# A change to a kernel

A Trainium2 kernel in raw Bass for eight cores. Each change is traced through the code before it is run; then its result is given, and at the end why.

## The inputs

From the reference program:

~~~python
kernel_name = 'mk_macaron_d1_jaxref_2048_83812c'
def setup_inputs(seed: int = 0):
    np.random.seed(seed)
    _w = jnp.asarray
    def _L0_attn_setup():
        import jax, jax.numpy as jnp
        import numpy as np
        import math
        HIDDEN = 2048
        NUM_HEADS = 16
        NUM_KV_HEADS = 4
        HEAD_DIM = 128
        GROUPS = NUM_HEADS // NUM_KV_HEADS
        BATCH = 1
        SEQ = 4096
        THETA = 10000.0
        def _rope(x):
            seq = x.shape[2]
            freqs = 1.0 / THETA ** (jnp.arange(0, HEAD_DIM, 2, dtype=jnp.float32) / HEAD_DIM)
            angles = jnp.arange(seq, dtype=jnp.float32)[:, None] * freqs[None, :]
            cos = jnp.cos(angles)[None, None]
            sin = jnp.sin(angles)[None, None]
            x1 = x[..., 0::2]
            x2 = x[..., 1::2]
            rot = jnp.stack([x1 * cos - x2 * sin, x1 * sin + x2 * cos], axis=-1)
            return rot.reshape(x.shape)
        key = jax.random.key(seed)
        kx, kq, kk, kv, ko = jax.random.split(key, 5)
        scale = 0.02
        x = jax.random.normal(kx, (BATCH, SEQ, HIDDEN), dtype=jnp.float32)
        Wq = jax.random.normal(kq, (NUM_HEADS * HEAD_DIM, HIDDEN), dtype=jnp.float32) * scale
        Wk = jax.random.normal(kk, (NUM_KV_HEADS * HEAD_DIM, HIDDEN), dtype=jnp.float32) * scale
        Wv = jax.random.normal(kv, (NUM_KV_HEADS * HEAD_DIM, HIDDEN), dtype=jnp.float32) * scale
        Wo = jax.random.normal(ko, (HIDDEN, NUM_HEADS * HEAD_DIM), dtype=jnp.float32) * scale
        return {'x': x, 'Wq': Wq, 'Wk': Wk, 'Wv': Wv, 'Wo': Wo}
    _L0_attn_in = _L0_attn_setup()
    def _L0_ffn_setup():
        import jax, jax.numpy as jnp
        import numpy as np
        EPS = 1e-08
        def _quantize(w):
            gamma = jnp.mean(jnp.abs(w))
            return jnp.clip(jnp.round(w / (gamma + EPS)), -1.0, 1.0)
        def _bitlinear(x, w):
            return jnp.matmul(x, _quantize(w).T)
        key = jax.random.key(seed)
        k1, k2, k3, k4 = jax.random.split(key, 4)
        d, h = (2048, 5632)
        x = jax.random.normal(k1, (4, 2048, d), dtype=jnp.float32)
        w1 = jax.random.normal(k2, (h, d), dtype=jnp.float32)
        w2 = jax.random.normal(k3, (h, d), dtype=jnp.float32)
        w3 = jax.random.normal(k4, (d, h), dtype=jnp.float32)
        return {'x': x, 'w1': w1, 'w2': w2, 'w3': w3}
    _L0_ffn_in = _L0_ffn_setup()
    _d = {
        "L0_attn_x": _L0_attn_in["x"],
        "L0_attn_Wq": _L0_attn_in["Wq"],
        "L0_attn_Wk": _L0_attn_in["Wk"],
        "L0_attn_Wv": _L0_attn_in["Wv"],
        "L0_attn_Wo": _L0_attn_in["Wo"],
        "L0_ffn_w1": _L0_ffn_in["w1"],
        "L0_ffn_w2": _L0_ffn_in["w2"],
        "L0_ffn_w3": _L0_ffn_in["w3"],
    }
    _x0 = _d["L0_attn_x"]
    _d["L0_attn_x"] = jax.random.normal(jax.random.fold_in(jax.random.key(seed), 1), (8, 2048, 2048), dtype=_x0.dtype)
    del _x0
    return _d
~~~

## The kernel

This version passes the check below. Parts that the changes do not touch are left out, as marked.

~~~python
import math
import numpy as np
import ml_dtypes
from collections import namedtuple
import concourse.bass as bass
import concourse.mybir as mybir
from concourse.bass_utils import run_bass_kernel_spmd
F32 = mybir.dt.float32
BF16 = mybir.dt.bfloat16
F8 = mybir.dt.float8e4
F16 = mybir.dt.float16
AF = mybir.ActivationFunctionType
ALU = mybir.AluOpType
AX = mybir.AxisListType
BF = ml_dtypes.bfloat16
P = 128
NEG = 1.0e30
NCORES = 8
S, D, F, HD, NKV = 2048, 2048, 5632, 128, 4
THETA = 1e4
TT = 512
NH = D // HD
KVD = NKV * HD
GROUPS = NH // NKV
DC = D // P
FC = F // P
KC = KVD // P
T128 = S // P
NTT = S // TT
TSUB = TT // P
NW = F * D
INVSQ = 1.0 / math.sqrt(HD)
FG = FC // 4
NSTEP = NTT * NH * TSUB
NSLOT = NSTEP + 4 + D // 512 * TSUB
LN2, LN3 = 16, 32
PRODUCTS = (("11", "11"), ("S2", "T2"), ("12", "21"), ("S3", "T3"), ("S1", "T1"), ("22", "T4"), ("S4", "22"))
NI = FC // 2
NP, NV, NA = 2 * len(PRODUCTS), 18, 6
NJ = NTT // 2
NB = NTT // 2
T1 = T128 // 2
NDB = D // 512
EPS = 1e-5
Job = namedtuple("Job", "kind m i slot load")
Up = namedtuple("Up", "bs bs3 wu wum wc wcm us u2 u3 ud sg pair0 s_wu s_wc s_tc s_fu s_fa s_fv")
def ws_jobs():
    pts = {}
    def add(key, kind, m, i, load=True):
        pts.setdefault(key, []).append((kind, m, i, load))
    for i in list(range(9, FC)) + list(range(9)):
        add(("G", 0, 0), "g", 0, i)
    for i in range(4):
        add(("G", 0, 1), "q", 0, i, False)
    g2, g3, q3 = list(range(6, FC)) + list(range(6)), list(range(FC)), list(range(FC))
    for g in range(FG):
        for tt in range(NB):
            for k in range(2):
                i = (g + 1) * 4 + 2 * tt + k
                if g < FG - 1:
                    add(("A", g, tt), "q", 0, i, i >= 9)
                elif tt == 1:
                    add(("A", g, tt), "q", 1, 2 * k, False)
                    add(("A", g, tt), "q", 1, 2 * k + 1, False)
            for _ in range(3 if g < 2 and tt == 0 else 2):
                if g2 and (g, tt) < (FG - 1, 1):
                    add(("A", g, tt), "g", 1, g2.pop(0))
    for g in range(FG):
        for tt in range(NB):
            for k in range(2):
                i = (g + 1) * 4 + 2 * tt + k
                if g < FG - 1:
                    add(("B", g, tt), "q", 1, i, i >= 6)
            if g < 10 and g % 5 < 4 and tt == 1 or g == FG - 1:
                add(("B", g, tt), "g", 2, g3.pop(0))
    for i in range(7):
        for _ in range(5):
            if g3:
                add(("U", i, 0), "g", 2, g3.pop(0))
# ... lines 80 to 87 stand in the diff
            if cast:
                n, r = cast.pop(0)
                add(("C", p, fg), "c", n, r)
    assert not (g2 or g3 or q3 or cast)
    out, nxt, held = {}, 0, {}
    for key, js in pts.items():
        for kind, m, i, load in js:
            if load:
                lo, hi = {"G": (0, 9), "A": (0, 9), "B": (0, 7), "U": (0, 7), "C": (5, 8 if kind == "c" else 9)}[key[0]]
                if not lo <= nxt < hi:
                    nxt = lo
                slot = nxt
                nxt += 1
                held[slot] = (m, i)
            else:
                slot = [s for s in held if held[s] == (m, i)][0]
            out.setdefault(key, []).append(Job(kind, m, i, slot, load))
    return out
def attention_slots():
    slots = {}
    def put(n, *item):
        slots.setdefault(n, []).append(item)
    def project(items, first, step):
        for i, it in enumerate(items):
            n = int(first + i * step)
            put(n, *it)
            if it[0] in "KQ":
                put(n + 1, "T", *it)
    def kvq(t):
        return ([("V", t, u) for u in range(TSUB)] + [("K", t, k) for k in range(KC)]
                + [("Q", t, h) for h in range(NH)])
    def norm(n, L):
        put(n, "LA", L)
        put(n + 1, "LB", L)
        put(n + 3, "LT", L)
    last = None
    for it in kvq(0):
        put(-1, *it)
        if last is not None and last[0] in "KQ":
            put(-1, "T", *last)
        last = it
    put(-1, "T", *last)
    for t in range(NTT):
        s0 = t * NH * TSUB
        o = [("O", t - 1, db, u) for db in range(NDB) for u in range(TSUB)] if t else []
        if t < NTT - 1:
            for u in range(TSUB):
                norm(s0 + (3 * u if t == 0 else 2 + 6 * u), LN2 + (t + 1) * TSUB + u)
            project(o, s0 + 5, 1.25)
            if t == 0:
                project(kvq(1), s0 + 14, 2)
            else:
                project(kvq(t + 1), s0 + 25, 1.5)
        else:
            for u in range(TSUB):
                norm(s0 + 4 + 5 * u, LN3 + u)
                norm(s0 + 40 + 6 * u, LN3 + TSUB + u)
            project(o, s0 + 5, 2.5)
    for u in range(TSUB):
        put(NSTEP + 5 + 2 * u, "B", u)
    put(NSTEP + 15, "S", 0)
    for db in range(NDB):
        for u in range(TSUB):
            put(NSTEP + 4 + db * TSUB + u, "O", NTT - 1, db, u)
    return slots
def build_program():
    nc = bass.Bass("TRN2", target_bir_lowering=False)
    def dram_in(name, shape, dt=F32):
        return nc.dram_tensor(name, shape, dt, kind="ExternalInput").ap()
    x_in = dram_in("x", [S, D])
    src = {"wq": dram_in("wq", [DC, P, D]), "wk": dram_in("wk", [KC, P, D]), "wv": dram_in("wv", [KC, P, D]),
           "wo": dram_in("wo", [DC, P, D]), 0: dram_in("w1", [FC, P, D]), 1: dram_in("w2", [FC, P, D]),
           2: dram_in("w3", [FC, P, D])}
    cid = dram_in("cid", [P, P], BF16)
    ctm = dram_in("ctm", [P, P], BF16)
    cpm = dram_in("cpm", [P, P], BF16)
    cropec = dram_in("cropec", [P, S])
    cropes = dram_in("cropes", [P, S])
    cones = dram_in("cones", [P, P])
    ceps = dram_in("ceps", [P, 1])
    y_out = nc.dram_tensor("y", [S, D], F32, kind="ExternalOutput").ap()
    X4 = x_in.rearrange("(b p) d -> p b d", p=P)
    Y4 = y_out.rearrange("(b p) d -> p b d", p=P)
# ... lines 171 to 176 left out
    wqd = [dram_tmp("Qw%d" % (m + 1), [FC, P, D], F8) for m in range(3)]
    sigd = dram_tmp("Dsig", [NTT * FG, P, 4 * TT], BF16)
    hidd = dram_tmp("Dhid", [NTT * FG, P, 4 * TT], BF16)
# ... lines 180 to 200 left out
    W3K = [at("W3K%d" % i, 16 + 8 * i, 4 * D, F8) for i in range(6)]
# ... lines 202 to 273 left out
    nth, load_no, before = {}, {}, {}
# ... lines 275 to 278 left out
        before[j] = in_slot[j.slot]
# ... lines 280 to 318 left out
    s_w3k = sems("s_w3keep", 6)
# ... lines 320 to 350 left out
    F1 = up_buffers("a", BS1, (148, 0), (156, 8), 16, 204, 1)
# ... lines 352 to 354 left out
    NIT = NB * FC
    NPASS = NTT * NDB
# ... lines 357 to 391 left out
    for n in range(-1, NSLOT):
# ... lines 393 to 403 left out
        for it in items(n):
# ... lines 405 to 408 left out
            elif it[0] in "KVQTO":
# ... lines 410 to 414 left out
                elif it[0] == "T":
                    g_read.append((s_sin, kq_no[it[1:]] + 1))
                elif it[0] == "V":
# ... lines 418 to 458 left out
    def ln_dst(L, b):
# ... lines 460 to 462 left out
        if L < LN2:
            part = (("11", "21"), ("T3", "22"))[(L - T1) // TSUB][b]
            return F1.bs3[part][:, :, u * 128:(u + 1) * 128]
# ... lines 466 to 504 left out
                if before[j] is not None:
                    wait_job_done(e, before[j])
                e.dma_start(out=WS[j.slot][:, :], in_=src[j.m][j.i, :, :]).then_inc(s_ws[j.slot], 16)
    def sync_x(e, t):
        if t >= 4:
            e.wait_ge(s_lnn, t - 3)
        e.dma_start(out=XIN[t % 4][:, :], in_=x_in[t * P:(t + 1) * P, :]).then_inc(s_x[t % 4], 16)
    def sync_x1(e, t):
        if t == T1:
            wait_job_done(e, last_job(7, "GAB"))
        else:
            e.wait_ge(s_lnn, t)
        e.dma_start(out=XN1[:, :], in_=x_in[t * P:(t + 1) * P, :]).then_inc(s_x1, 16)
    def sync_sigload(e, n):
        sl = (n + 2) % 4
        if n < 4:
            e.wait_ge(s_sst[sl], stores_in_slot(NB * FG, 4, sl))
            e.wait_ge(s_sst[n], 16)
        else:
            e.wait_ge(s_hst[sl], 16 * (n // 4))
        e.dma_start(out=SIG[sl][:, :], in_=sigd[n, :, :]).then_inc(s_sld[sl], 16)
    def sync_hidload(e, tt, fg):
        n = fg * NTT + tt
        if tt > 0:
            e.wait_ge(s_dn, (4 * tt - 1) * FG + fg + 1)
        e.dma_start(out=HID[:, fg * 4 * TT:(fg + 1) * 4 * TT], in_=hidd[n, :, :]).then_inc(s_hld[fg], 16)
    def sync_xn(e, L):
        tt = L % 16 // TSUB
        for c in range(4 * tt, 4 * tt + 4):
            if L < LN3:
                e.wait_ge(s_r1[c % 3], 16 * (c // 3 + 1))
            else:
                e.wait_ge(s_r2[c % 2], 16 * (c // 2 + 1))
        if L > LN2:
            e.wait_ge(s_lnn, L)
        row = L % 16 * P
        e.dma_start(out=xn_of(L)[:, :], in_=(r1d if L < LN3 else r2d)[row:row + P, :]).then_inc(s_xn, 16)
    def sync_wa(e, k):
        w = wa_use[k]
        if k >= 8:
            e.wait_ge(s_f, wa_last[wa_use[k - 8]] + 1)
        e.dma_start(out=WA[k % 8][:, :], in_=qd_t[w[0]][w[1], :, :]).then_inc(s_wa[k % 8], 16)
    def sync_rope(e, t):
        if t > 0:
            e.wait_ge(s_cos, t * (KC + NH))
            e.wait_ge(s_sin, t * (KC + NH))
        e.dma_start(out=ROPE[:, 0:TT], in_=cropec[:, t * TT:(t + 1) * TT]).then_inc(s_rope, 16)
        e.dma_start(out=ROPE[:, TT:2 * TT], in_=cropes[:, t * TT:(t + 1) * TT]).then_inc(s_rope, 16)
    def wait_w3_dumped(e, i):
        e.wait_ge(s_qd[i % 8], 16 * (i // 8 + 1))
    def sync_w3(e, r):
        i = W3_RING[r % len(W3_RING)]
        if r >= 8:
            e.wait_ge(s_dn, w3_ring_step(r - 8) + 1)
        if r < len(W3_RING):
            wait_w3_dumped(e, i)
        e.dma_start(out=WR[r % 8][:, :], in_=wqd[2][i, :, :]).then_inc(s_w3[r % 8], 16)
    def prog_sync(e):
        for d, s_ in consts:
            e.dma_start(out=d[:, :], in_=s_[:, :]).then_inc(s_const, 16)
        sync_x(e, 0)
        sync_x(e, 1)
        for k, j in enumerate(jobs_at("G", 0, 0)):
            if before[j] is not None:
                e.wait_ge(s_g, nth[before[j]])
            e.dma_start(out=WS[j.slot][:, :], in_=src[0][j.i, :, :]).then_inc(s_ws[j.slot], 16)
            if k in (0, 1):
                sync_x(e, k + 2)
            if k - 11 in LN1_AT and LN1_AT.index(k - 11) + 4 < T1:
                sync_x(e, LN1_AT.index(k - 11) + 4)
        for g in range(FG):
            for tt in range(NB):
                sync_ws(e, "A", g, tt)
        for n in range(2):
            sync_sigload(e, n)
        for n in range(2):
            sync_ws(e, "B", 0, n)
        for n in range(NB * FG):
            if n + 2 < NB * FG:
                sync_ws(e, "B", (n + 2) // NB, n % NB)
# ... lines 585 to 592 stand in the diff
            wait_job_done(e, last_job(sl, "GABU"))
        for k in range(4):
            e.wait_ge(s_hst[k], stores_in_slot(NB * FG, 4, (k - 2) % 4))
        for fg in range(4):
            sync_hidload(e, 0, fg)
        for i in range(W3_UP - 8, W3_UP):
            wait_w3_dumped(e, i)
        for r in range(8):
            sync_w3(e, r)
        for fg in range(4, FG):
            sync_hidload(e, 0, fg)
        e.wait_ge(F1.s_fu, NP * NI)
        e.wait_ge(F1.s_fv, NV * NI)
        for k in range(4):
            e.wait_ge(s_hst1[k], 2 * stores_in_slot(NI, 4, k))
        for p in range(NPASS):
            tt, db = divmod(p, NDB)
            for fg in range(FG):
                L = p * FG + fg
# ... lines 612 to 622 stand in the diff
                if fg == 2:
                    if p >= 3:
                        e.wait_ge(s_r1[p % 3], 16 * (p // 3))
                    e.dma_start(out=XR[p % 3][:, :].rearrange("p (b d) -> p b d", b=TSUB),
                                in_=X4[:, tt * TSUB:(tt + 1) * TSUB, db * 512:(db + 1) * 512]).then_inc(s_xr[p % 3], 16)
                if p in LN2_AT and fg == 0:
                    sync_xn(e, LN2 + LN2_AT.index(p))
            if p == NPASS - 2:
                for i in range(2):
                    e.wait_ge(s_cd[i], 16 * NCAST // 2)
                for k in range(4):
                    sync_wa(e, k)
        e.wait_ge(s_dn, NPASS * FG)
        sync_rope(e, 0)
        k = 4
        for n in range(-1, NSLOT):
            while k < len(wa_use) and wa_issue[k] <= n:
                sync_wa(e, k)
                k += 1
            for it in (items(0) + items(1) if n < 0 else items(n + 2)):
                if it[0] == "LA":
                    sync_xn(e, it[1])
            if n >= 0 and n % 64 == 4 and n // 64 < NTT - 1:
                sync_rope(e, n // 64 + 1)
            if n == NSTEP + 4:
                sync_wu(e, F2, 0)
                sync_wu(e, F2, 1)
        for j in range(NJ):
            for i in range(2, NI):
                sync_wu(e, F2, j * NI + i)
                if i == NI - 2:
                    for L in range(len(W3R)):
                        sync_w3b(e, j * ND + L)
            for l in range(ND):
                if l >= len(W3R):
                    sync_w3b(e, j * ND + l)
                if l % FG == 2:
                    sync_yr(e, j, l // FG)
                if j == 0 and l >= LN_STEP and l % LN_STEP == 0 and l // LN_STEP <= n_late:
                    sync_xn(e, LN3 + n_late + l // LN_STEP - 1)
                if j == 0 and l in (70, 78):
                    sync_wu(e, F2, NI + (l - 70) // 8)
    def sync_wu(e, F, n):
        j, i = divmod(n, NI)
        if n >= 2:
            e.wait_ge(F.s_fu, NP * (n - 1))
        elif F is F2:
            e.wait_ge(s_pt, blk0[NSTEP])
            e.wait_ge(s_kr, NTT * (KC + NH))
        elif n == 0:
            e.wait_ge(s_lnn, T128)
        else:
            e.wait_ge(s_up, 2 * NIT)
        if n == NI + 1:
            e.wait_ge(s_lntr, 2 * (LN3 + 2 * n_late))
        for m in range(2):
            if F is F1:
                for ft in (2 * i, 2 * i + 1):
                    G = ft // 4 + FG * m
                    e.wait_ge(s_wd[G % 2 * 4 + ft % 4], 16 * (G // 2 + 1))
            e.dma_start(out=F.wu[n % 2][:, m * 2 * D:(m + 1) * 2 * D].rearrange("p (c d) -> p c d", c=2),
                        in_=wqd[m][2 * i:2 * i + 2, :, :].rearrange("c p d -> p c d")).then_inc(F.s_wu[n % 2], 16)
    def sync_w3b(e, L):
        if L == 0:
            e.wait_ge(s_lntr, 2 * (LN3 + n_late))
            for k in range(2):
                e.wait_ge(s_r2[k], 16 * NPASS // 2)
        if L >= len(W3R):
            e.wait_ge(s_fd, L - len(W3R) + 1)
        e.dma_start(out=W3R[L % len(W3R)][:, :], in_=wqd[2][L % FC, :, :]).then_inc(s_w3b[L % len(W3R)], 16)
    def sync_yr(e, j, lp):
        p = j * NJ * NDB + lp
        if lp < 3:
            e.wait_ge(F2.s_fu, NP * NI * (j + 1))
            e.wait_ge(F2.s_fa, NA * NI * (j + 1))
            e.wait_ge(F2.s_fv, NV * NI * (j + 1))
        if p >= 3:
            e.wait_ge(s_ys[p % 3], 16 * (p // 3))
        tt, db = divmod(p, NDB)
        e.dma_start(out=YR[p % 3][:, :].rearrange("p (b d) -> p b d", b=TSUB),
                    in_=R24[:, tt * TSUB:(tt + 1) * TSUB, db * 512:(db + 1) * 512]).then_inc(s_yr[p % 3], 16)
    def pool_dumps(e, ph, a, b):
        for j in jobs_at(ph, a, b):
            if j.kind == "q":
                e.wait_ge(s_q, nth[j])
                if j.m < 2:
                    sl = (j.i // 4 + FG * j.m) % 2 * 4 + j.i % 4
                    e.dma_start(out=wqd[j.m][j.i, :, :], in_=WR[sl][:, :]).then_inc(s_wd[sl], 16)
                else:
                    e.dma_start(out=wqd[2][j.i, :, :], in_=w3_stage(j.i)[:, :]).then_inc(s_qd[j.i % 8], 16)
            elif j.kind == "c":
                k = nth[j] - 1
                e.wait_ge(s_c, k + 1)
                e.dma_start(out=qd_t[j.m][j.i, :, :], in_=CO[k % 2][:, :]).then_inc(s_cd[k % 2], 16)
    def pool_res(e, t, db):
        c = t * NDB + db
        if c >= 2:
            e.wait_ge(s_r2[c % 2], 16 * (c // 2))
        e.dma_start(out=RES[c % 2][:, :].rearrange("p (b d) -> p b d", b=TSUB),
                    in_=R14[:, t * TSUB:(t + 1) * TSUB, db * 512:(db + 1) * 512]).then_inc(s_res[c % 2], 16)
    def pool_r2(e, t, db):
        c = t * NDB + db
        e.wait_ge(s_ores, TSUB * (c + 1))
        e.dma_start(out=R24[:, t * TSUB:(t + 1) * TSUB, db * 512:(db + 1) * 512],
                    in_=RES[c % 2][:, :].rearrange("p (b d) -> p b d", b=TSUB)).then_inc(s_r2[c % 2], 16)
    def pool_norm(e, m):
        e.wait_ge(s_rc, m + 1)
        for b, (k0, rn) in enumerate(nblocks(m)):
            e.tensor_scalar(out=PP[m % 3][:, k0 * 128:(k0 + rn) * 128], in0=PP[m % 3][:, k0 * 128:(k0 + rn) * 128],
                            scalar1=rs2[:, m % 2:m % 2 + 1], scalar2=1.0,
                            op0=ALU.mult, op1=ALU.mult).then_inc(s_nrm, 1)
    def pool_cos(e, it):
        i = kq_no[it]
        e.wait_ge(s_rope, 32 * (it[1] + 1))
        e.wait_ge(s_kqev, i + 1)
        if i >= 2:
            e.wait_ge(s_kr, i - 1)
        e.tensor_tensor(out=SC1[i % 2][:, :], in0=KST[i % 2][:, :], in1=ROPE[:, 0:TT], op=ALU.mult).then_inc(s_cos, 1)
    def pool_add(e, it):
        i = kq_no[it]
        if it[0] == "K":
            dst = AK[:, it[2] * S + it[1] * TT:it[2] * S + (it[1] + 1) * TT]
        else:
            dst = AQO[it[1] % 2][:, it[2] * TT:(it[2] + 1) * TT]
        e.wait_ge(s_cos, i + 1)
        e.wait_ge(s_sin, i + 1)
        e.tensor_tensor(out=dst, in0=SC1[i % 2][:, :], in1=SC2[i % 2][:, :], op=ALU.add).then_inc(s_kr, 1)
    def prog_pool(e):
        pool_dumps(e, "G", 0, 1)
        for n in range(NB * FG):
            e.wait_ge(s_sig, 4 * (n + 1))
            e.dma_start(out=sigd[n, :, :], in_=SIG[n % 4][:, :]).then_inc(s_sst[n % 4], 16)
            pool_dumps(e, "A", n // NB, n % NB)
# ... lines 756 to 764 stand in the diff
            pool_dumps(e, "U", n, 0)
            e.wait_ge(F1.s_fv, NV * (n + 1))
            for b in range(NB):
                e.dma_start(out=hidd[n // 2 * NTT + NB + b, :, n % 2 * 2 * TT:(n % 2 + 1) * 2 * TT],
                            in_=HIDST[n % 4][:, b * 2 * TT:(b + 1) * 2 * TT]).then_inc(s_hst1[n % 4], 16)
        for p in range(NPASS):
            for fg in range(FG):
                pool_dumps(e, "C", p, fg)
            e.wait_ge(s_cev, 4 * (p + 1))
            tt, db = divmod(p, NDB)
            e.dma_start(out=R14[:, tt * TSUB:(tt + 1) * TSUB, db * 512:(db + 1) * 512],
                        in_=XR[p % 3][:, :].rearrange("p (b d) -> p b d", b=TSUB)).then_inc(s_r1[p % 3], 16)
        for n in range(-1, NSLOT):
            if n == 0:
                for i in range(3):
                    e.wait_ge(s_r1[i], stores_in_slot(NPASS, 3, i))
            if 0 <= n - 1 < NSTEP:
                pool_norm(e, n - 1)
            for it in items(n):
                if it[0] in "KQ":
                    pool_cos(e, it)
                elif it[0] == "T":
                    pool_add(e, it[1:])
            if n == 0:
                pool_res(e, 0, 0)
                pool_res(e, 0, 1)
            for it in items(n - 2):
                if it[0] == "O" and it[3] == TSUB - 1:
                    pool_r2(e, it[1], it[2])
            for it in items(n - 4):
                if it[0] == "O" and it[3] == TSUB - 1:
                    c = it[1] * NDB + it[2] + 2
                    if c < NPASS:
                        pool_res(e, c // NDB, c % NDB)
            for it in items(n):
                if it[0] == "S":
                    pool_sums(e, F2, it[1])
        pool_r2(e, NTT - 1, NDB - 1)
        for j in range(NJ):
            for i in range(1, NI):
                pool_sums(e, F2, j * NI + i)
            for lp in range(NJ * NDB):
                p = j * NJ * NDB + lp
                if j == 0 and lp == NJ * NDB - 1:
                    pool_sums(e, F2, NI)
                tt, db = divmod(p, NDB)
                e.wait_ge(s_fy, 4 * (p + 1))
                e.dma_start(out=Y4[:, tt * TSUB:(tt + 1) * TSUB, db * 512:(db + 1) * 512],
                            in_=YR[p % 3][:, :].rearrange("p (b d) -> p b d", b=TSUB)).then_inc(s_ys[p % 3], 16)
        for i in range(3):
            e.wait_ge(s_ys[i], stores_in_slot(NPASS, 3, i))
    def pool_sums(e, F, n):
        w, c, s = F.wum[n % 2], F.wcm[n % 2], F.s_wc
        a11, a12, a21, a22 = (w[:, :, FACT[k]:FACT[k] + 1024] for k in ("11", "12", "21", "22"))
        if n >= 2:
            e.wait_ge(F.s_fu, NP * (n - 1))
        elif F is F2:
            e.wait_ge(s_exp, NSTEP)
        elif n == 0:
            e.wait_ge(s_lntr, 2 * T128)
        if n == NI:
            e.wait_ge(s_ys[0], 16 * 3)
        if n == NI + 1:
            e.wait_ge(s_ys[2], 16 * 2)
        e.wait_ge(F.s_wu[n % 2], 32 * (n // 2 + 1))
        e.tensor_tensor(out=c[:, 0, :, :], in0=a21, in1=a22, op=ALU.add, saturate=False).then_inc(s, 1)
        e.wait_ge(s, 4 * n + 1)
        e.tensor_tensor(out=c[:, 1, :, :], in0=c[:, 0, :, :], in1=a11, op=ALU.subtract,
                        saturate=False).then_inc(s, 1)
        e.tensor_tensor(out=c[:, 2, :, :], in0=a11, in1=a21, op=ALU.subtract, saturate=False).then_inc(s, 1)
        e.wait_ge(s, 4 * n + 2)
        e.tensor_tensor(out=c[:, 3, :, :], in0=a12, in1=c[:, 1, :, :], op=ALU.subtract,
                        saturate=False).then_inc(s, 1)
    def pe_ln2(e, L, stg):
        e.wait_ge(s_lnn, L + 1)
        for b in range(2):
            if L == T1:
                e.wait_ge(s_thr, 4)
            if L > 0:
                e.wait_ge(s_lnev, 2 * (L - 1) + b + 1)
# ... lines 845 to 854 left out
    def pe_up(e, G, tt):
        for fi in range(4):
            i = (G * NB + tt) * 4 + fi
# ... lines 858 to 864 left out
            elif i >= 6:
                e.wait_ge(s_sig, i - 5)
            w = WR[G % 2 * 4 + fi]
            for k in range(DC):
                mm = e.matmul(BANK[i % 6], w[:, k * 128:(k + 1) * 128],
                              HT[:, (k * NB + tt) * TT:(k * NB + tt + 1) * TT], start=(k == 0), stop=(k == DC - 1))
# ... lines 871 to 969 left out
    def prog_pe(e):
# ... lines 971 to 975 left out
        for n in range(NB * FG):
            pe_up(e, n // NB, n % NB)
        for n in range(NB * FG):
            pe_up(e, FG + n // NB, n % NB)
# ... lines 980 to 983 left out
        for n in range(NI):
            if n == 9:
                pe_thr(e, 2)
            pe_step(e, F1, 0, n)
        for p in range(NPASS):
            tt, db = divmod(p, NDB)
            bk = pair_banks(2 * p) + pair_banks(2 * p + 1)
            for fg in range(FG):
# ... lines 992 to 998 left out
                else:
                    c = L % FC - 8
                    e.wait_ge(s_w3k[c // 4], 16)
                    w = W3K[c // 4][:, c % 4 * D:(c % 4 + 1) * D]
                hs = [(0, 1), (2, 3)] if fg == 0 else [(0, 1, 2, 3)]
                for us in hs:
                    if fg == 0:
                        q = 2 * p + us[0] // 2
                        if q < 3:
                            e.wait_ge(F1.s_fv, NV * NI - NV + (13, 16, 11)[q])
# ... lines 1009 to 1020 left out
        for n in range(-1, NSLOT):
# ... lines 1022 to 1027 left out
            for it in items(n):
                if it[0] == "LT":
                    pe_lnt(e, it[1])
                elif it[0] == "K" or it[0] == "Q":
                    pe_kq(e, it)
                elif it[0] == "T":
                    pe_perm(e, it)
                elif it[0] == "V":
                    pe_v(e, it)
                elif it[0] == "O":
# ... lines 1038 to 1070 left out
    def pair_read(F, r, w):
        if r < 0 and F is F1:
            return s_hid, NIT + 2 * r + w + 1
        if r < 0:
            return (s_scev, chunk0[NSTEP]) if r < -1 else (s_ores, NTT * DC)
# ... lines 1076 to 1153 left out
    def act_jobs(e, ph, a, b):
        for j in jobs_at(ph, a, b):
            if j.kind == "g":
                act_gamma(e, j)
            elif j.kind == "c":
# ... lines 1159 to 1169 left out
    def prog_act(e):
# ... lines 1171 to 1180 left out
        for n in range(NB * FG):
# ... lines 1182 to 1190 left out
            act_jobs(e, "A", n // NB, n % NB)
        for n in range(NB * FG):
# ... lines 1193 to 1195 left out
            act_jobs(e, "B", n // NB, n % NB)
        for n in range(NI):
            if n == 9:
                act_thr(e, 2)
            act_up(e, F1, 0, n)
        for p in range(NPASS):
            for fg in range(FG):
                act_jobs(e, "C", p, fg)
# ... lines 1204 to 1207 left out
        for n in range(-1, NSLOT):
# ... lines 1209 to 1217 left out
            for it in items(n):
                if it[0] == "LA":
                    act_sqrt(e, it[1])
                elif it[0] == "LT":
                    act_lnt(e, it[1])
                elif it[0] == "K" or it[0] == "Q":
                    act_kq(e, it)
                elif it[0] == "V":
# ... lines 1226 to 1233 left out
    def act_up(e, F, j, n):
        a = up_pair(F, n, 0)
        todo = list(jobs_at("U", n, 0)) if F is F1 else []
        assert len(todo) <= 5
        def one_job():
            if todo and todo[0].kind == "g":
                act_gamma(e, todo.pop(0))
# ... lines 1241 to 1282 left out
    def dve_xsums(e, F, j, u):
        b = {k: F.bs3[k][:, :, u * 128:(u + 1) * 128] for k in F.bs3}
        if F is F1:
# ... lines 1286 to 1296 left out
    def dve_up(e, F, j, n):
# ... lines 1298 to 1300 left out
        todo = [k for k in jobs_at("U", n, 0) if k.kind == "q"] if F is F1 else []
        def add(acc, q, w, out, done=0):
            if done:
                e.wait_ge(F.s_fv, v0 + done)
            e.wait_ge(F.s_fu, f0 + 2 * q + w + 1)
            e.tensor_tensor(out=out[w][:, :], in0=acc[w][:, :], in1=up_pair(F, n, q)[w],
                            op=ALU.add).then_inc(F.s_fv, 1)
        def hidden(sig, x2, half, block, done):
            if F is F1:
# ... lines 1310 to 1319 left out
        for w in range(2):
            e.wait_ge(F.s_fa, a0 + w + 1)
            add(us, 1, w, u2)
        for w in range(2):
            add(us, 2, w, us, 1 + w)
        for w in range(2):
            add(u2, 3, w, u3)
        hidden(0, us, 0, 0, 4)
        dve_quantise_these(e, todo[0:1])
        for w in range(2):
            add(u3, 4, w, ud, 5 + w)
            add(u2, 4, w, u2)
        dve_quantise_these(e, todo[1:2])
        for w in range(2):
            add(u3, 5, w, u3, 8 + 2 * w)
        hidden(1, ud, 1, 1, 10)
        dve_quantise_these(e, todo[2:3])
        for w in range(2):
            add(u2, 6, w, u2, 9 + 2 * w)
# ... lines 1339 to 1350 left out
    def dve_thr(e, m):
        e.wait_ge(s_g, g_end[m])
        e.tensor_reduce(out=G3[:, m:m + 1], in_=GP[:, m * FC:(m + 1) * FC], axis=AX.X,
                        op=ALU.add).then_inc(s_gred, 1)
    def dve_quantise(e, ph, a, b):
        dve_quantise_these(e, [j for j in jobs_at(ph, a, b) if j.kind == "q"])
    def dve_quantise_these(e, todo):
        for j in todo:
# ... lines 1359 to 1361 left out
            if j.m < 2:
# ... lines 1363 to 1365 left out
                if G >= 2:
                    e.wait_ge(s_up, ((G - 2) * NB + NB - 1) * 4 + j.i % 4 + 1)
                    e.wait_ge(s_wd[sl], 16 * (G // 2))
            else:
# ... lines 1370 to 1372 left out
                elif j.i < 8:
                    e.wait_ge(s_up, 2 * NIT)
                    e.wait_ge(s_wd[j.i], 16 * 11)
                elif j.i < W3_UP:
# ... lines 1377 to 1385 left out
    def dve_scores(e, n):
        t, h, u, klen = step(n)
        for c in range(t + 1):
# ... lines 1389 to 1393 left out
            elif n >= 2:
# ... lines 1395 to 1419 left out
    def dve_o(e, it):
# ... lines 1421 to 1425 left out
        e.scalar_tensor_tensor(out=RES[c % 2][:, u * 512:(u + 1) * 512], in0=g_bank(it), scalar=1.0,
                               in1=RES[c % 2][:, u * 512:(u + 1) * 512],
                               op0=ALU.mult, op1=ALU.add).then_inc(s_ores, 1)
    def prog_dve(e):
# ... lines 1430 to 1433 left out
        for n in range(NB * FG):
            if n == NB * FG - 1:
                dve_thr(e, 1)
            dve_quantise(e, "A", n // NB, n % NB)
        for n in range(NB * FG):
# ... lines 1439 to 1446 left out
            dve_quantise(e, "B", n // NB, n % NB)
            if n in LN1_B:
                dve_ln_x1(e, T1 + LN1_B.index(n))
            for u in sum_at(n):
                dve_xsums(e, F1, 0, u)
        for n in range(NI):
            if n == 8:
                dve_thr(e, 2)
            if n < 4:
                e.wait_ge(s_hst[n], stores_in_slot(NB * FG, 4, (n - 2) % 4))
            else:
                e.wait_ge(s_hst1[n % 4], 32 * (n // 4))
            dve_up(e, F1, 0, n)
        for p in range(NPASS):
            tt, db = divmod(p, NDB)
            for fg in range(FG):
                dve_quantise(e, "C", p, fg)
# ... lines 1464 to 1469 left out
            for u in range(TSUB):
                e.scalar_tensor_tensor(out=XR[p % 3][:, u * 512:(u + 1) * 512], in0=bk[u], scalar=0.5,
                                       in1=XR[p % 3][:, u * 512:(u + 1) * 512],
                                       op0=ALU.mult, op1=ALU.add).then_inc(s_cev, 1)
        for n in range(-1, NSLOT):
# ... lines 1475 to 1483 left out
            for it in items(n):
                if it[0] == "LA":
                    dve_la(e, it[1])
                elif it[0] == "LB":
                    dve_lb(e, it[1])
                elif it[0] == "T":
                    dve_sin(e, it)
                elif it[0] == "O":
                    dve_o(e, it)
                elif it[0] == "B":
                    dve_xsums(e, F2, 0, it[1])
        for j in range(NJ):
# ... lines 1496 to 1500 left out
            for lp in range(NJ * NDB):
# ... lines 1502 to 1513 left out
                for u in range(TSUB):
                    e.scalar_tensor_tensor(out=YR[p % 3][:, u * 512:(u + 1) * 512], in0=bk[u], scalar=0.5,
                                           in1=YR[p % 3][:, u * 512:(u + 1) * 512],
                                           op0=ALU.mult, op1=ALU.add).then_inc(s_fy, 1)
# ... lines 1518 to 1582 left out
~~~

## The check

Each version is built for the chip and then run in the instruction-level simulator with its race detector on. The run must end, and the outputs must be finite and agree with the reference within bounds. A version can fail by a data race, a semaphore race, a deadlock, NaN or inf, wrong values, a read of memory that it has not written, or a refusal by the build. The simulator fills memory that was never written with NaN and refuses most reads of bytes that still belong to an earlier tile.

## Change 1, to the kernel above

~~~diff
--- before.py
+++ after.py
@@ -80,8 +80,9 @@
     for i in range(9, 21):
         for _ in range(3):
             add(("U", i, 0), "q", 2, q3.pop(0))
-    for fg in range(8):
-        add(("C", 0, fg), "q", 2, q3.pop(0))
+    for p in range(2):
+        for fg in range(1, FG, 3):
+            add(("C", p, fg), "q", 2, q3.pop(0))
     cast = [(n, r) for n, c in (("wk", KC), ("wv", KC), ("wq", DC), ("wo", DC)) for r in range(c)]
     for p in range(1, 4 * NTT):
         for fg in range(7, FG) if p == 1 else range(0, FG, 3):
@@ -585,8 +586,11 @@
                 sync_sigload(e, n + 2)
             if n + 2 in LN1_B:
                 sync_x1(e, T1 + LN1_B.index(n + 2))
+            if n == NB * FG - 4:
+                sync_wu(e, F1, 0)
         for i in range(NI):
-            sync_wu(e, F1, i)
+            if i > 0:
+                sync_wu(e, F1, i)
             sync_ws(e, "U", i, 0)
         e.wait_ge(s_g, NG)
         for sl in range(7):
@@ -612,11 +616,11 @@
                 i = db * FG + fg
                 if L >= 8 and i in W3_RING:
                     sync_w3(e, w3_ring_no(L))
-                elif tt == 0 and i % 4 == 0 and i >= 8:
-                    for c in range(i, i + 4):
+                if L % 4 == 0 and L < 24:
+                    for c in range(L + 8, L + 12):
                         wait_w3_dumped(e, c)
-                    e.dma_start(out=W3K[i // 4 - 2][:, :].rearrange("p (c d) -> p c d", c=4),
-                                in_=wqd[2][i:i + 4, :, :].rearrange("c p d -> p c d")).then_inc(s_w3k[i // 4 - 2], 16)
+                    e.dma_start(out=W3K[L // 4][:, :].rearrange("p (c d) -> p c d", c=4),
+                                in_=wqd[2][L + 8:L + 12, :, :].rearrange("c p d -> p c d")).then_inc(s_w3k[L // 4], 16)
                 if tt > 0 and db == 0:
                     sync_hidload(e, tt, fg)
                 sync_ws(e, "C", p, fg)
@@ -756,9 +760,10 @@
         for n in range(NB * FG):
             e.wait_ge(s_hid, 4 * (n + 1))
             g, tt = divmod(n, NB)
+            if n == NB * FG - 2:
+                pool_sums(e, F1, 0)
             e.dma_start(out=hidd[g * NTT + tt, :, :], in_=SIG[(n + 2) % 4][:, :]).then_inc(s_hst[(n + 2) % 4], 16)
             pool_dumps(e, "B", g, tt)
-        pool_sums(e, F1, 0)
         for n in range(NI):
             if n + 1 < NI:
                 pool_sums(e, F1, n + 1)
~~~

### Trace

1. The hunks, in diff order, with FC=44, FG=11, NB=2, NI=22, NPASS=16, TSUB=4.
 - `ws_jobs`: the last eight w3 quantise jobs move from `("C",0,0..7)` to `("C",p,fg)` with p=0,1 and fg=1,4,7,10. This touches the key order of `pts`, WS slots 5..8, and s_ws/s_q/s_qd through `nth` and `before`.
 - `prog_sync`, B loop: `sync_wu(e, F1, 0)` moves to n=18. It touches F1.wu[0], s_lnn, s_wd and F1.s_wu[0].
 - `prog_sync`, U loop: i=0 is skipped there.
 - `prog_sync`, pass loop: W3K loads go from i=8,12,..,28 to L=0,4,..,20 and become an `if`. They touch W3K[0..5], s_qd and s_w3k.
 - `prog_pool`: `pool_sums(e, F1, 0)` moves from after the B loop to n=20, before that trip's hidd store. It touches F1.wcm[0], s_lntr, F1.s_wu, F1.s_wc and s_hst.

2. Count of the w3 jobs. `for i in range(9, 21)` with three pops takes q3 items 0..35. `range(1, FG, 3)` is 1,4,7,10, so two passes take 36..43. All 44 are consumed, and the `assert not (g2 or g3 or q3 or cast)` clause for q3 holds. Casts number 4+4+16+16=40; p=1 takes four and the passes after it four each, so they also run out.

3. Key order in `pts`. `add` uses `pts.setdefault(key, [])`, so a key's place is where it is first added. The new loop inserts (C,0,1), (C,0,4), (C,0,7), (C,0,10), (C,1,1), (C,1,4), (C,1,7), (C,1,10). The cast loop then runs p=1 over fg=7,8,9,10. Keys (C,1,7) and (C,1,10) already exist and receive wk0 and wk3 after their q job. Keys (C,1,8) and (C,1,9) are new and land after (C,1,10). Previously the q keys were all p=0 and the cast keys followed in running order, so the dictionary order was the program order. Does anything depend on that?

4. Slot assignment depends on it: `for key, js in pts.items():` advances `nxt`. Its value on entry to C follows from the load counts.
 - G: 44 loads over 9 slots. A: 35 q loads (i>=9) and 44 g loads, giving 123 in total, and 123 mod 9 = 6.
 - B over 7 slots: 38 q loads (i>=6) and 10 g loads, so 6+48=54, and 54 mod 7 = 5.
 - U: 34 g and 36 q loads, 70 in total, a multiple of 7, so `nxt` is 5.
 C, with q in [5,9) and c in [5,8), in dictionary order:
 - (0,1) w3 36 slot 5; (0,4) 37 slot 6; (0,7) 38 slot 7; (0,10) 39 slot 8.
 - (1,1) 40 slot 5; (1,4) 41 slot 6.
 - (1,7) 42 slot 7, then wk0: 8 is out of range, so slot 5.
 - (1,10) 43 slot 6, then wk3 slot 7.
 - (1,8) wk1: 8 is out of range, slot 5.
 - (1,9) wk2 slot 6.
 Therefore wk2, which runs at fg=9, follows w3 row 43 in slot 6, although row 43 runs at fg=10.

5. What the loads wait on. In `sync_ws`, `if before[j] is not None: wait_job_done(e, before[j])` precedes the dma_start. `before[j] = in_slot[j.slot]` is printed; the loop header around it is left out. `out` is filled through `out.setdefault(key, [])` in the order of `pts`, so a walk over the returned dictionary reaches row 43 before wk2. A walk sorted by key would put C before G and U, which fits no phase order, and the old dictionary order already was the running order. On that reading, `before[wk2]` is the q job (2,43).

6. Run by hand on the sync queue, p=1. fg=1 loads row 40, fg=4 row 41, and fg=7 row 42 and wk0. At fg=8 wk1 waits for wk0, which is already loaded, so it can be satisfied. At fg=9 wk2 waits for row 43 to be quantised. Row 43's own load is `sync_ws(e, "C", 1, 10)`, one trip later on the same queue. Can the wait be met some other way? For a q job the done count is s_q at `nth[j]`, as in `e.wait_ge(s_q, nth[j])` in `pool_dumps`. Row 43 is the forty-fourth and last w3 job, so only its quantise can bring s_q to that value, and the DVE does that in `dve_quantise(e, "C", 1, 10)` from data sync has not yet loaded. Sync stands on its own later instruction, a cycle with no other exit.

7. The same reordering reaches `nth` of the casts. In dictionary order the casts are wk0, wk3, wk1, wk2, so nth is 1,2,3,4, while the running order is wk0, wk1, wk2, wk3. At (1,8) Pool does `e.wait_ge(s_c, k + 1)` with nth 3 when only two casts have run. CO[k % 2] for wk3 and wk1 would be 1 and 0, out of step with the running order as well. This also disturbs the protocol, but the sync wait at fg=9 is fatal without it.

8. Early `sync_wu(e, F1, 0)`. It waits s_lnn >= 16, and s_wd for ft=0,1 at G=0 and G=11: 16 and 16*(11//2+1)=96. Pool issues those dumps in the A phase, as the pool A loop precedes its B loop. The s_lnn wait needs all `sync_x1` calls of B issued first. At n=18 those up to index 20 have been issued; whether `LN1_B` holds 21 is in left-out lines. What occupied offset 148 KB earlier is also left out. Neither yields a fault from printed lines.

9. Early `pool_sums(e, F1, 0)` at n=20. It waits s_lntr >= 32 and F1.s_wu[0] >= 32, the latter from the two DMAs of `for m in range(2)`. It sits after the s_hid wait of n=20 and before the store of n=20, so that store is later. Stores 0..19 are already issued. For a cycle, the last layer-norm transposes would have to need store 20; the lines that could show this are left out, so this stays open and is not counted.

10. W3K loads. L=0,4,8,12,16,20 fetch rows 8..11 up to 28..31 into W3K[0..5], and PE reads `W3K[c // 4]` with c=L%FC-8, so the mapping matches. `wait_w3_dumped` needs rows up to 31, which lie among the 36 of U. Rows 32..43 are ring rows, if any: from L=8 on the pass loop tests `W3_RING`, whose definition is left out. Moved-up writes at 16 to 64 KB follow the waits on F1.s_fu, F1.s_fv and s_hst1, so the F1 users that count those semaphores have finished. A dump of row 43 at (1,10) precedes its use at step 43, trip p=3, fg=10. This part closes as far as printed.

11. Weighing. The stall of step 6 is met on every schedule, since one queue issues its loads in order and waits for a later one of its own. It rests on the left-out header of the `before` loop following dictionary order, which the slot assignment itself visibly does. Of the open points in steps 8 and 9, those of the s_lnn and s_lntr waits would also end in waiting, if anywhere. The forecast is that sync stops at pass 1, fg=9, with DVE waiting for row 43 and the rest behind it.

Verdict before the run: it deadlocks (chance of passing: 7 in 100).

### Result

The version deadlocked.

~~~text
DeadlockException: Deadlock detected!
simulate(): machine quiescent with 5 timeline(s) still parked — deadlock:
  Core 0: DVE waits for SP, SP waits for DVE.
  Core 0: DVE is stuck at I-35327 (EventSemaphore, just after kernel.py:1388): s_ws6 (Sem107) is 512 and must be >= 528. SP I-44765 (DMACopy, kernel.py:508) would add 16, but comes 1 instruction after I-44764, where SP is stuck; 13 more instructions would add to it.
  Core 0: SP is stuck at I-44764 (EventSemaphore, just before kernel.py:508): s_quantised (Sem111) is 131 and must be >= 132. DVE I-35333 (TensorScalarPtr, kernel.py:1388) would add 1, but comes 6 instructions after I-35327, where DVE is stuck.
  Core 0: PE is stuck at I-7177 (EventSemaphore, just before kernel.py:1019): s_downev (Sem193) is 4 and must be >= 6. DVE I-35336 (TensorScalarPtr, kernel.py:1476) would add 1, but comes 9 instructions after I-35327, where DVE is stuck; 59 more instructions would add to it.
  Core 0: ACT is stuck at I-29749 (EventSemaphore, just before kernel.py:1168): s_ws6 (Sem107) is 512 and must be >= 544. SP I-44765 (DMACopy, kernel.py:508) would add 16, but comes 1 instruction after I-44764, where SP is stuck; 13 more instructions would add to it.
  Core 0: PL is stuck at I-42189 (EventSemaphore, just before kernel.py:720): s_cast (Sem112) is 2 and must be >= 3. ACT I-29751 (Activation, kernel.py:1168) would add 1, but comes 2 instructions after I-29749, where ACT is stuck; 37 more instructions would add to it.
~~~

## Trying a fix

Steps 4 to 6 found it: SP waits for `s_quantised` 132, the count of w3 row 43, in front of wk2's load into slot 6; DVE waits for row 43's load, `s_ws6` 528. The keys need running order. Row 43 also stays off slot 8, which casts avoid.

~~~diff
--- before.py
+++ after.py
@@ -82,6 +82,8 @@
             add(("U", i, 0), "q", 2, q3.pop(0))
     for p in range(2):
-        for fg in range(1, FG, 3):
-            add(("C", p, fg), "q", 2, q3.pop(0))
+        for fg in range(FG):
+            pts.setdefault(("C", p, fg), [])
+            if fg % 3 == 1:
+                add(("C", p, fg), "q", 2, q3.pop(0))
     cast = [(n, r) for n, c in (("wk", KC), ("wv", KC), ("wq", DC), ("wo", DC)) for r in range(c)]
     for p in range(1, 4 * NTT):
@@ -95,5 +97,5 @@
         for kind, m, i, load in js:
             if load:
-                lo, hi = {"G": (0, 9), "A": (0, 9), "B": (0, 7), "U": (0, 7), "C": (5, 8 if kind == "c" else 9)}[key[0]]
+                lo, hi = {"G": (0, 9), "A": (0, 9), "B": (0, 7), "U": (0, 7), "C": (5, 8 if kind == "c" or key[1] else 9)}[key[0]]
                 if not lo <= nxt < hi:
                     nxt = lo
~~~

Slots become 5, 6, 7, 8 for rows 36 to 39; 5, 6, 7 for 40 to 42; 5, 6, 7 for wk0 to wk2; 5 for row 43; 6 for wk3. Every predecessor then runs earlier, and casts count 1, 2, 3, 4 in order. The run already passed the moved sums. The remaining risk is left-out staging of row 43 beside the casts, or a later fault the stall hid. Chance of passing: 84 in 100.

The patched version passed the check.

The run confirms that the cycle is gone and nothing it hid shows; the patched version was not run on a chip. Entering the keys in running order cures the fault and keeps every moved job. The two parts of the patch were not run apart, and the key order alone breaks the cycle by the code; the slot limit only guesses that slot 8 may be unsafe in pass 1. It makes row 43's load in slot 5 wait for wk0's cast, where slot 8 would have waited for row 39.

## Why change 1 failed

A queue cannot wait for work that only its own later instruction can feed; the rule comes from the code and the message. Before the change the w3 keys lay in pass 0 and the cast keys began in pass 1, so insertion order was running order. The Trainium skill on debugging hangs lists unsatisfiable semaphore waits as a cause, so a chip would hang too (not run).

The trace in hindsight. The forecast was right, by the right cause. Step 6 decided it, on the slots of step 4; a recount of 13+7+10+2 loads in slot 6 gives the 512 at which DVE stood.

Step 7 is false in part: "CO[k % 2] for wk3 and wk1 would be 1 and 0, out of step with the running order". wk3 gives 1 in both orders (k=1 and k=3); wk1 (0 for 1) and wk2 (1 for 0) are the ones that differ. Its Pool wait is confirmed by `s_cast` at 2, needing 3.

Step 5 rested on the left-out `before` header; the result bears it out. Step 8 is false in part where it says "Pool issues those dumps in the A phase": the dumps for G=0, rows 0 and 1 of w1, are issued by `pool_dumps(e, "G", 0, 1)` before the A loop, and only those for G=11 come in the A phase. Both still precede the B loop, so its conclusion stands. The open doubts of steps 8 and 9 are settled: SP and Pool were past both early calls when the failing version stalled, and the patched version passes with them.

To carry over. When jobs are moved in a schedule that is built as a dictionary and then numbered in insertion order, check that keys still enter in the order in which the engines run them, above all where two loops add keys to the same pass.
